# Wavelet and state-space image block with a quantised gated feed-forward layer

A Trainium2 kernel in raw Bass, and a series of changes to it. Each change is traced through the code, then its result is given.

The kernel handles the images in two halves: Haar bands, a state-space mixer and two normalisations come first, then a feed-forward layer on int8-range values held as bf16. Five queues run in one block. Sync and scalar issue the loads, the tensor engine does transposes and matmuls into eight PSUM banks, and scalar, vector and gpsimd normalise, quantise, activate and add. SBUF arenas are reused phase by phase, and the helper `own(half, k)` gives half 0 banks 4 to 7 and half 1 banks 0 to 3. All order between queues comes from counting semaphores with explicit waits. Warm-up matmuls fill the tensor engine's idle stretches, and nothing reads their results.

## The inputs

The reference program's inputs, by name, type and shape:

~~~text
x: float32 [8, 256, 256, 1]
L0_tok_Wa: float32 [1024, 1]
L0_tok_ba: float32 [1]
L0_tok_Wd1: float32 [3072, 3]
L0_tok_bd1: float32 [3]
L0_tok_Wd2: float32 [12288, 3]
L0_tok_bd2: float32 [3]
L0_tok_Wd3: float32 [49152, 3]
L0_tok_bd3: float32 [3]
L0_attn_A: float32 [64]
L0_attn_Wb: float32 [256, 64]
L0_attn_bb: float32 [64]
L0_attn_Wc: float32 [64, 256]
L0_attn_bc: float32 [256]
L0_attn_Wd: float32 [256, 256]
L0_attn_bd: float32 [256]
L0_attn_Wdelta: float32 [256, 64]
L0_attn_bdelta: float32 [64]
L0_ffn_clip_x: float32 [1]
L0_ffn_clip_down: float32 [1]
L0_ffn_w_gate: float32 [704, 256]
L0_ffn_w_up: float32 [704, 256]
L0_ffn_w_down: float32 [256, 704]
~~~

## The kernel

This version passes the check below. Parts that the changes do not touch are left out, as marked.

~~~python
from contextlib import ExitStack
import concourse.bass as bass
from concourse import mybir
def build_tower(nc, x, dot_weights, mixer_weights, channel_params, row_params, gate_rows, up_rows, down_rows, out):
    fp32, bf16, i16 = mybir.dt.float32, mybir.dt.bfloat16, mybir.dt.int16
    ALU, ACT, AX = mybir.AluOpType, mybir.ActivationFunctionType, mybir.AxisListType
    P = 128
    IMAGES, T, C, _ = x.shape
    HALVES = 2
    B = IMAGES // HALVES
    S = P // B
    R = T // S
    CH = C // P
    HID = P // 2
    INTER = down_rows.shape[2] - HID
    NT = INTER // P
    REST = INTER - NT * P
    TILES = NT + 1
    BLK = 512
    NBLK = HALVES * P * R // BLK
    TPB = BLK // P
    PAIR = B // 2 * T
    QMAX = 127.0
    EPS = 1e-5
    NW = 10
    A_, V_, H_, D_ = range(4)
    REF_ORDER = (H_, V_, D_)
    with ExitStack() as ctx:
        def sb(name, shape, dt=fp32):
            return ctx.enter_context(nc.sbuf_tensor(name, shape, dt))
        def sem(name):
            return ctx.enter_context(nc.semaphore(name))
        class Arena:
            def __init__(self, name, floats):
                self.tensor, self.floats, self.at = sb(name, [P, floats]), floats, 0
            def take(self, shape, dt=fp32, size=4):
                n = 1
                for k in shape[1:]:
                    n *= k
                words = n * size // 4
                v = self.tensor[0:shape[0], self.at:self.at + words]
                self.at += words
                assert self.at <= self.floats
                if dt != fp32:
                    v = v.bitcast(dt)
                names = "abcde"[:len(shape) - 1]
                sizes = dict(zip(names, shape[1:]))
                return v.rearrange(f"p ({' '.join(names)}) -> p {' '.join(names)}", **sizes) if len(names) > 1 else v
            def clear(self):
                self.at = 0
# ... lines 51 to 64 left out
        FIRST_LOADS = tuple(slice(r, r + R // 4) for r in range(0, R, R // 4))
# ... lines 66 to 132 left out
        xtop = sb("xtop", [P, 1])
        gmax1 = sb("gmax1", [P, 1])
        xscale = sb("xscale", [P, 1])
        xinv = sb("xinv", [P, 1])
        gscale = sb("gscale", [P, 2, TILES])
        state_mem.clear()
        xq_i = state_mem.take([P, HALVES, R, C], i16, 2)
        xq = state_mem.take([P, HALVES, R, C], bf16, 2)
        xqT = state_mem.take([P, NBLK, TPB, CH, P], bf16, 2)
        first_i = state_mem.take([P, CH, BLK], i16, 2)
        NU = NBLK * NT + NBLK // 2
        SIL, UPS = 5, 2
        silu = state_mem.take([P, SIL, BLK])
        early.clear()
        act = early.take([P, NU, BLK])
        wdn_i = early.take([P, CH, TILES * P], i16, 2)
        amax = sb("amax", [P, NU // 2])
        atop = sb("atop", [P, 1])
        amax1 = sb("amax1", [P, 1])
        ascale = sb("ascale", [P, 1])
        ainv = sb("ainv", [P, 1])
        raw.clear()
        act_i = raw.take([P, NU, BLK], i16, 2)
        up_s = raw.take([P, UPS, BLK])
        middle.clear()
        act_q = middle.take([P, NU, BLK], bf16, 2)
        WARM_NORM, WARM_PROJECT, WARM_FFN, WARM_DOWN, WARM_SCALE, WARM_FIRST = 2, 4, 8, 12, 3, 5
        NPAIR = HALVES * R // 2
        state_mem.clear()
        scaled = state_mem.take([P, 4, 2 * C])
        early.clear()
        res = early.take([P, NPAIR, 2 * C])
        bank = [ctx.enter_context(nc.psum_tensor(f"bank{n}", [P, 512], fp32)) for n in range(8)]
        OWN = [4, 0]
        def own(half, k):
            return bank[OWN[half] + k]
        def xn_bank(c):
            return bank[6 + c][:, :]
        DN_BANK = own(0, 1)
        def down_bank(n, i):
            return bank[0 if (n, i) == (NPAIR - 1, 1) else n]
        x_in = [sem(f"x_in{n}") for n in range(len(FIRST_LOADS) + 1)]
        wT_in = sem("wT_in")
        mixer_in, col_in, rows_sem = sem("mixer_in"), sem("col_in"), sem("rows_sem")
        gate_in, up_in, down_in = sem("gate_in"), sem("up_in"), sem("down_in")
        consts, pool_seq = sem("consts"), sem("pool_seq")
        ident_ready = sem("ident_ready")
# ... lines 180 to 196 left out
        wqT_in = [sem(f"wqT_in{kind}") for kind in range(3)]
        xqT_in = [sem(f"xqT_in{k}") for k in range(NBLK)]
        dn_row_ready = sem("dn_row_ready")
        diag_ready, dn_psum = sem("diag_ready"), sem("dn_psum")
        clip_e = sem("clip_e")
        xmax_ready, xinv_ready = sem("xmax_ready"), sem("xinv_ready")
        xtop_ready, xtops_psum = sem("xtop_ready"), sem("xtops_psum")
        atop_ready, atops_psum = sem("atop_ready"), sem("atops_psum")
        xqi_ready, gscale_ready = sem("xqi_ready"), sem("gscale_ready")
        first_ready = sem("first_ready")
        xq_ready, xqT_psum, xqT_ready = sem("xq_ready"), sem("xqT_psum"), sem("xqT_ready")
        gate_done, up_done, silu_ready, act_ready = sem("gate_done"), sem("up_done"), sem("silu_ready"), sem("act_ready")
        amax_ready, ainv_ready = sem("amax_ready"), sem("ainv_ready")
        up_out, pool_act_ready = sem("up_out"), sem("pool_act_ready")
        acti_ready, actq_ready = sem("acti_ready"), sem("actq_ready")
        down_done, scaled_ready, res_ready = sem("down_done"), sem("scaled_ready"), sem("res_ready")
        dve_res_ready, stored = sem("dve_res_ready"), sem("stored")
        class Steps:
            def __init__(self, engine, semaphore):
                self.engine, self.semaphore, self.n = engine, semaphore, 0
            def mark(self, instruction):
                self.n += 1
                instruction.then_inc(self.semaphore, 1)
                return self.n
            def wait(self, n):
                self.engine.wait_ge(self.semaphore, n)
            def link(self, instruction):
                self.wait(self.mark(instruction))
# ... lines 225 to 234 left out
        UNITS_BY_BLOCK = [sum(1 for _, k0, k1 in units if max(k0, k1 or 0) <= k) for k in range(NBLK)]
        QUANT_ORDER, BLOCK_DONE = [], {}
# ... lines 237 to 241 left out
        ROUND_ON_DVE = QUANT_ORDER[0:6:2] + QUANT_ORDER[7::3]
        GROUPS = ((1, 0), (0, 1))
        GROUP_ORDER = ((0, 1, 2, 3), (1, 0, 2, 3))
        LAST_ACT_ROWS = 5
        ACT_ROWS = (R // 2, R - 2)
        XN_FIRST = (0, ACT_ROWS[0])
        LATE_FIRST = (0, R - ACT_ROWS[0])
        XN_ALL, LATE_ALL = sum(ACT_ROWS), HALVES * R - sum(ACT_ROWS)
        POOL_PAIRS = (0, 1, 2, 3)
        BLOCKS_BY_UNIT = 2
        POOL_UNITS = range(1, NU - 2, 2)
        def pool_units(n):
            return sum(1 for u in range(n) if u in POOL_UNITS)
        def dve_units(n):
            return n - pool_units(n)
        block = ctx.enter_context(nc.Block())
        @block.sync
        def _(sp_eng):
            xv = x.rearrange("(h b) (s r) c o -> h (b s) r (c o)", h=HALVES, s=S)
            for n, rows in enumerate(FIRST_LOADS):
                sp_eng.dma_start(xt[0:P // 2, 0, rows, :], xv[0][0:P // 2, rows, :]).then_inc(x_in[n], 16)
            sp_eng.dma_start(wT[:, :], dot_weights).then_inc(wT_in, 16)
            sp_eng.dma_start(xt[:, 1, :, :], xv[1]).then_inc(x_in[-1], 16)
            sp_eng.dma_start(bias10[:, :], row_params[0:1, 2 * C:2 * C + NW]).then_inc(rows_sem, 16)
            sp_eng.dma_start(bias_rows[:, :], row_params[0, 0:2 * C].partition_broadcast(P)).then_inc(bias_in, 16)
            sp_eng.dma_start(cols[:, :], channel_params).then_inc(col_in, 16)
            sp_eng.dma_start(wg_f[:, :, :], gate_rows).then_inc(gate_in, 16)
            sp_eng.dma_start(wu_f[:, :, :], up_rows).then_inc(up_in, 16)
            sp_eng.dma_start(wdn_f[:, :, :], down_rows).then_inc(down_in, 16)
            sp_eng.dma_start(mixer_w[:, :], mixer_weights).then_inc(mixer_in, 16)
            sp_eng.wait_ge(wq_ready, 1)
            sp_eng.dma_start(wqT[:, 0:12, :], wg_q[:, :, :].rearrange("p t c -> p (t c)"), transpose=True).then_inc(wqT_in[0], 16)
            sp_eng.wait_ge(wq_ready, 2)
            sp_eng.dma_start(wqT[:, 12:24, :], wu_q[:, :, :].rearrange("p t c -> p (t c)"), transpose=True).then_inc(wqT_in[1], 16)
            sp_eng.wait_ge(wq_ready, 3)
            for c in range(CH):
                sp_eng.dma_start(wqT[:, 24 + c:36:CH, :], wdn_q[:, c, :], transpose=True).then_inc(wqT_in[2], 16)
            for k in range(1, NBLK):
                half, g = divmod(k, R // TPB)
                sp_eng.wait_ge(xq_ready, k)
                sp_eng.dma_start(xqT[:, k, :, :, :].rearrange("p i c n -> p (i c) n"),
                                 xq[:, half, g * TPB:(g + 1) * TPB, :].rearrange("p r c -> p (r c)"),
                                 transpose=True).then_inc(xqT_in[k], 16)
            ov = out.rearrange("(h b) (s q r) c -> h q (b s) (r c)", h=HALVES, s=S, r=2)
            on_dve = 0
            for n in range(NPAIR):
                for cut in ((slice(0, 2 * C),) if n < NPAIR - 1 else (slice(0, C), slice(C, 2 * C))):
                    if n in POOL_PAIRS:
                        sp_eng.wait_ge(res_ready, POOL_PAIRS.index(n) + 1)
                    else:
                        on_dve += 1
                        sp_eng.wait_ge(dve_res_ready, on_dve)
                    sp_eng.dma_start(ov[n // (R // 2)][n % (R // 2)][:, cut], res[:, n, cut]).then_inc(stored, 16)
            sp_eng.wait_ge(stored, 16 * (NPAIR + 1))
        @block.gpsimd
        def _(pool):
            seq = Steps(pool, pool_seq)
            seq.mark(nc.gpsimd.memset(ident[:, :], 0.0))
            seq.link(nc.gpsimd.memset(ones[:, :], 1.0))
            nc.gpsimd.affine_select(out=ident[:, :], in_=ident[:, :], compare_op=ALU.not_equal, fill=1.0, base=0,
                                    pattern=[[-1, P]], channel_multiplier=1).then_inc(ident_ready, 1)
            seq.link(nc.gpsimd.affine_select(out=same_image[:, :], in_=ones[:, :], compare_op=ALU.is_ge, fill=0.0,
                                             base=0, pattern=[[-S, B], [0, S]], channel_multiplier=1))
            nc.gpsimd.affine_select(out=same_image[:, :], in_=same_image[:, :], compare_op=ALU.is_ge, fill=0.0,
                                    base=S - 1, pattern=[[S, B], [0, S]], channel_multiplier=-1).then_inc(pool_seq, 1)
            seq.n += 1
            seq.link(nc.gpsimd.memset(own_strip[:, :], 0.0))
            for b in range(B):
                step = nc.gpsimd.affine_select(out=own_strip[:, :], in_=own_strip[:, :], compare_op=ALU.not_equal, fill=1.0,
                                               base=-S * b, pattern=[[-1, S]], channel_multiplier=1)
                if b == B - 1:
                    step.then_inc(own_ready, 1)
                else:
                    seq.link(step)
            for k, scale in enumerate((0.25, 0.0625, 0.015625, 0.015625)):
                seq.mark(nc.gpsimd.memset(level_scale[:, k:k + 1], scale))
            seq.mark(nc.gpsimd.memset(wabs[:, 2, CH:TILES], 1.0))
            seq.link(nc.gpsimd.memset(restart[:, :], 1.0))
            seq.link(nc.gpsimd.memset(restart[:, 0:PAIR:T], 0.0))
            for half in range(HALVES):
                seq.link(nc.gpsimd.memset(edn[:, half, 0:PAIR:T], 1.0))
            nc.gpsimd.memset(eps[:, :], EPS).then_inc(consts, 1)
            def add_bias(half):
                pool.wait_ge(hT_ready, half + 1)
                for n in range(R // 2):
                    rows = h[:, half, 2 * n:2 * n + 2, :]
                    nc.gpsimd.tensor_tensor(rows, rows, bias.unsqueeze(1).to_broadcast([P, 2, C]),
                                            ALU.add).then_inc(biased, 1)
            def clamp_weights(kind):
                pool.wait_ge(wi_ready, kind + 1)
                src, dst = ((wg_i, wg_q), (wu_i, wu_q), (wdn_i, wdn_q))[kind]
                nc.gpsimd.tensor_scalar(dst[:, :, :], src[:, :, :], QMAX, -QMAX - 1.0, ALU.min, ALU.max).then_inc(wq_ready, 1)
            pool.wait_ge(bias_in, 16)
            pool.wait_ge(stats_ready, 1)
            bias = bias_rows[:, 0:C]
            seq.link(nc.gpsimd.tensor_tensor(bias, bias, bias_rows[:, C:2 * C], ALU.add))
            for half in range(HALVES):
                pool.wait_ge(xn_ready, XN_FIRST[half] + ACT_ROWS[half])
                pool.wait_ge(xn_late_ready, LATE_FIRST[half] + R - ACT_ROWS[half])
                if half == 1:
                    clamp_weights(0)
                add_bias(half)
            clamp_weights(1)
            clamp_weights(2)
            for m, u in enumerate(POOL_UNITS):
                pool.wait_ge(silu_ready, u + 1)
                pool.wait_ge(up_out, m + 1)
                nc.gpsimd.tensor_tensor(act[:, u, :], up_s[:, m % UPS, :], silu[:, u % SIL, :],
                                        ALU.mult).then_inc(pool_act_ready, 1)
            for n in POOL_PAIRS:
                half, g = divmod(n, R // 2)
                pool.wait_ge(scaled_ready, POOL_PAIRS.index(n) + 1)
                nc.gpsimd.tensor_tensor(res[:, n, :], scaled[:, n % 4, :],
                                        h[:, half, 2 * g:2 * g + 2, :].rearrange("p r c -> p (r c)"),
                                        ALU.add).then_inc(res_ready, 1)
        @block.tensor
        def _(pe):
            def transpose(dst, src, eye):
                return nc.tensor.transpose(dst, src, eye)
            def keep_warm(count, into):
                for _ in range(count):
                    nc.tensor.matmul(into[:, :], ident16[:, :], restart[:, 0:PAIR // 2].bitcast(bf16), start=True, stop=True)
            def spread(dst, column):
                return transpose(dst, column.to_broadcast([P, P]), ident[:, :])
# ... lines 366 to 427 left out
            def down_scales_spread():
                pe.wait_ge(diag_ready, 1)
                for c in range(CH):
                    last = nc.tensor.matmul(DN_BANK[:, c * P:(c + 1) * P], ones[:, :], diag[:, c, :],
                                            start=True, stop=True)
                last.then_inc(dn_psum, 1)
            def xn_transposed(half, g):
                for c in range(CH):
                    for i in range(4):
# ... lines 437 to 439 left out
                        else:
                            pe.wait_ge(xn_ready, XN_FIRST[half] + r + 1)
                        last = transpose(own(half, 2 * g + c)[:, i * P:(i + 1) * P],
                                         xn[:, half, r, c * P:(c + 1) * P], ident[:, :])
# ... lines 444 to 455 left out
            MIX = [2, 3, 0, 1]
# ... lines 457 to 467 left out
            def mix_state(half, banks):
                pe.wait_ge(hT_ready, half + 1)
                for n in banks:
                    for i in range(2):
                        dst = own(half, MIX[n])[:, i * C:(i + 1) * C]
                        for pair in range(2):
                            p = slice(pair * HID, (pair + 1) * HID)
                            last = nc.tensor.matmul(dst[p, :], hT[p, half, 2 * n + i::R], wc_t[p, :], start=False,
                                                    stop=True, skip_group_check=True)
                    last.then_inc(mix_done, 1)
            def first_block_transposed():
                pe.wait_ge(xn_ready, XN_ALL + TPB)
                pe.wait_ge(mix_added, R)
                for c in range(CH):
                    for i in range(TPB):
                        last = transpose(xn_bank(c)[:, i * P:(i + 1) * P], xn[:, 0, i, c * P:(c + 1) * P], ident[:, :])
                    last.then_inc(xqT_psum, 1)
            def gate_up(u):
                t, k0, k1 = units[u]
                k = max(k0, k1 or 0)
                if u == 0:
                    pe.wait_ge(xqT_ready, CH)
                    pe.wait_ge(wqT_in[0], 16)
                    pe.wait_ge(wqT_in[1], 16)
                if u == 2:
                    pe.wait_ge(dn_row_ready, 1)
                if k and t == 0:
                    pe.wait_ge(xqT_in[k], 16)
                for kind, done in ((0, gate_done), (1, up_done)):
                    if u >= 3:
                        if kind == 0:
                            pe.wait_ge(silu_ready, u - 2)
                        elif u - 3 in POOL_UNITS:
                            pe.wait_ge(up_out, pool_units(u - 2))
                        else:
                            pe.wait_ge(act_ready, dve_units(u - 2))
                    dst = bank[2 * (u % 3) + kind]
                    for n, k in enumerate((k0,) if k1 is None else (k0, k1)):
                        for c in range(CH):
                            w = wqT[:, 12 * kind + 2 * t + c, :]
                            if k1 is None:
                                last = nc.tensor.matmul(dst[:, :], w, xqT[:, k, :, c, :], start=(c == 0), stop=(c == CH - 1))
                            else:
                                last = nc.tensor.matmul(dst[n * REST:(n + 1) * REST, :], w[:, 0:REST],
                                                        xqT[:, k, :, c, :], start=(c == 0), stop=(c == CH - 1))
                    last.then_inc(done, 1)
# ... lines 514 to 529 left out
            def down(n):
                pe.wait_ge(actq_ready, BLOCK_DONE[2 * n // TPB])
                for i in range(2):
                    if (n, i) == (NPAIR - 1, 1):
                        pe.wait_ge(scaled_ready, 1)
                    for t in range(TILES):
                        last = down_tile(n, i, t, start=(t == 0), stop=(t == NT))
                    if i == 1 or n == NPAIR - 1:
                        last.then_inc(down_done, 1)
            pe.wait_ge(ident_ready, 1)
            pe.wait_ge(x_in[0], 32)
            for _ in range(10):
                nc.tensor.matmul(own(0, 0)[:, 0:P], ident[:, :], ident[:, :], start=True, stop=True)
            for m in range(3):
                bands_transposed(0, m)
            finest_dots(0, 0)
            finest_dots(0, 1)
            bands_transposed(0, 3)
            finest_dots(0, 2)
            coarse_dots(0)
# ... lines 550 to 568 left out
            xn_transposed(1, GROUPS[1][0])
            mix_direct(0, (3,))
            xn_transposed(1, GROUPS[1][1])
            projections(1)
            mix_state(0, range(R // 2))
            mix_direct(1, range(R // 2))
            mix_state(1, range(R // 2))
            pe.wait_ge(mix_added, R // 2)
            down_scales_spread()
            first_block_transposed()
            pe.wait_ge(xmax_ready, 1)
            keep_warm(WARM_FFN, own(1, 3))
            pe.wait_ge(xtop_ready, 1)
            spread(own(1, 2)[:, 0:P], xtop[:, 0:1]).then_inc(xtops_psum, 1)
            keep_warm(WARM_FIRST, own(1, 3))
            for u in range(NU):
                gate_up(u)
            keep_warm(WARM_DOWN, bank[6])
            pe.wait_ge(atop_ready, 1)
            spread(bank[6][:, 0:P], atop[:, 0:1]).then_inc(atops_psum, 1)
            pe.wait_ge(wqT_in[2], 16 * CH)
            keep_warm(WARM_SCALE, bank[7])
            for k in range(BLOCKS_BY_UNIT):
                down_block(k)
# ... lines 593 to 595 left out
        def _(sc):
            seq = Steps(sc, act_seq)
            def coefficients():
                sc.wait_ge(col_in, 16)
                seq.mark(nc.scalar.activation(acol[:, 3:4], cols[:, 0:1], ACT.Relu))
                seq.link(nc.scalar.activation(acol[:, 0:1], cols[:, 0:1], ACT.Abs))
                seq.link(nc.scalar.activation(acol[:, 1:2], acol[:, 0:1], ACT.Exp, scale=-1.0))
                nc.scalar.activation(sig[:, 0, :], cols[:, 3:5], ACT.Exp, scale=-1.0).then_inc(clip_e, 1)
                nc.scalar.activation(acol[:, 2:3], acol[:, 1:2], ACT.Ln, bias=1.0).then_inc(acol_parts, 1)
            def bands_out(half, groups):
                for m in groups:
                    sc.wait_ge(bT_psum[half], m + 1)
                    g = GROUP_ORDER[half][m]
                    nc.scalar.activation(bandT[:, half, 4 * g:4 * g + 4, :].rearrange("p n q -> p (n q)"),
                                         own(half, m)[:, :], ACT.Copy).then_inc(bT_ready[half], 1)
            def haar_level_out(n):
                sc.wait_ge(haar_psum, n)
                size = (R * C) >> (2 * n)
                nc.scalar.activation(band[n][:, 1, :, :].rearrange("p b m -> p (b m)"), own(0, n + 1)[:, 0:size],
                                     ACT.Copy).then_inc(haar_out, 1)
            def softmax_exp(half):
                sc.wait_ge(z_ready, half + 1)
                nc.scalar.activation(ez[:, half, :], zc[:, half, :], ACT.Exp).then_inc(ez_ready, 1)
            def scale_vertical(half, levels):
                sc.wait_ge(wts_ready, half + 1)
                for n in levels:
                    nc.scalar.activation(vband[n][:, half, :], band[n][:, half, V_, :], ACT.Copy,
                                         scale=wts[:, half, 3 * n + 1:3 * n + 2]).then_inc(v_ready, 1)
            def quantise_weights(kind):
                if kind == 0:
                    sc.wait_ge(winv_ready, 1)
                if kind < 2:
                    for t in range(TILES):
# ... lines 629 to 634 left out
            def down_scales_out():
                sc.wait_ge(dn_psum, 1)
                nc.scalar.activation(dn_row[:, :], DN_BANK[:, 0:C], ACT.Copy).then_inc(dn_row_ready, 1)
            def inverse_std(norm, half):
                sc.wait_ge(stats_ready, norm * HALVES + half + 1)
                seq.link(nc.scalar.activation(var[:, norm, half, :], stats[:, norm, half, :, 2], ACT.Ln, bias=eps[:, :],
                                              scale=1.0 / C))
                nc.scalar.activation(rstd[:, norm, half, :], var[:, norm, half, :], ACT.Exp, scale=-0.5).then_inc(rstd_ready, 1)
            def normalise(norm, half, rows):
                sc.wait_ge(nmr_ready, norm * HALVES + half + 1)
                for r in rows:
                    nc.scalar.activation(xn[:, half, r, :], h[:, half, r, :], ACT.Identity,
                                         bias=nmr[:, norm, half, r:r + 1],
                                         scale=rstd[:, norm, half, r:r + 1]).then_inc(xn_ready, 1)
            def xn_out(half, parts):
                for m in parts:
                    g = GROUPS[half][m]
                    for c in range(CH):
                        k = 2 * g + c
                        sc.wait_ge(xnT_psum, 4 * half + 2 * m + c + 1)
                        nc.scalar.activation(xnT[:, half, c, 4 * g * P:4 * (g + 1) * P], own(half, k)[:, :],
                                             ACT.Copy).then_inc(xnT_ready, 1)
            def softplus(half):
                sc.wait_ge(proj_done, 2 * half + 1)
                z = own(half, 0)[:, :].rearrange("p (r q) -> p q r", r=R)
                images = lambda v: v[:, half, :].rearrange("p (q r) -> p q r", r=R)
# ... lines 661 to 663 left out
                seq.link(nc.scalar.activation(za[:, half, :], za[:, half, :], ACT.Exp, scale=-1.0))
                nc.scalar.activation(sp[:, half, :], za[:, half, :], ACT.Ln, bias=1.0).then_inc(sp_ready, 1)
            def decays(half):
                sc.wait_ge(alog_ready, half + 1)
                v = lambda t: t[:, half, :].rearrange("p (a t) -> p a t", t=T)
                nc.scalar.activation(v(edn)[:, :, 1:T], v(alog)[:, :, 0:T - 1], ACT.Exp, scale=-1.0).then_inc(edn_ready, 1)
                nc.scalar.activation(eup[:, half, :], alog[:, half, :], ACT.Exp).then_inc(eup_ready, 1)
            xv = x.rearrange("(h b) (s r) c o -> h (b s) r (c o)", h=HALVES, s=S)
            for n, rows in enumerate(FIRST_LOADS):
                sc.dma_start(xt[P // 2:P, 0, rows, :], xv[0][P // 2:P, rows, :]).then_inc(x_in[n], 16)
            nc.scalar.preload_act_table_set("natural_log_exp_and_others")
            sc.wait_ge(own_ready, 1)
            for level, (lo, hi) in enumerate(((0, 3), (3, 6), (6, NW))):
                nc.scalar.activation(strip_mask[:, lo:hi, :], own_strip[:, :].unsqueeze(1).to_broadcast([P, hi - lo, S]),
                                     ACT.Copy, scale=0.5 ** (level + 1)).then_inc(mask_ready, 1)
            sc.wait_ge(ident_ready, 1)
            nc.scalar.activation(minus_ident[:, :], ident[:, :], ACT.Copy, scale=-1.0).then_inc(minus_ready, 1)
            bands_out(0, range(4))
            coefficients()
# ... lines 683 to 688 left out
            bands_out(1, (3,))
            sc.wait_ge(consts, 1)
            inverse_std(0, 0)
            normalise(0, 0, range(ACT_ROWS[0] - 1))
# ... lines 693 to 706 left out
            decays(1)
            quantise_weights(1)
            quantise_weights(2)
            inverse_std(1, 0)
            normalise(1, 0, range(R))
            down_scales_out()
            inverse_std(1, 1)
            normalise(1, 1, range(LAST_ACT_ROWS))
            nc.scalar.preload_act_table_set("silu_and_others")
            sc.wait_ge(xqT_psum, 2)
            sc.wait_ge(xinv_ready, 1)
            nc.scalar.activation(first_i[:, 1, :], xn_bank(1), ACT.Copy, scale=xinv[:, :]).then_inc(first_ready, 1)
            nc.scalar.activation(xq_i[:, 0, TPB:R, :], xn[:, 0, TPB:R, :], ACT.Copy, scale=xinv[:, :]).then_inc(xqi_ready, 1)
            sc.wait_ge(gscale_ready, 1)
            for u, (t, k0, k1) in enumerate(units):
                sc.wait_ge(gate_done, u + 1)
                if u >= SIL:
                    if u - SIL in POOL_UNITS:
                        sc.wait_ge(pool_act_ready, pool_units(u - SIL + 1))
                    else:
                        sc.wait_ge(act_ready, dve_units(u - SIL + 1))
                nc.scalar.activation(silu[:, u % SIL, :], bank[2 * (u % 3)][:, :], ACT.Silu,
                                     scale=gscale[:, 0, t:t + 1]).then_inc(silu_ready, 1)
                if u in POOL_UNITS:
                    sc.wait_ge(up_done, u + 1)
                    m = pool_units(u)
                    if m >= UPS:
                        sc.wait_ge(pool_act_ready, m - UPS + 1)
                    nc.scalar.activation(up_s[:, m % UPS, :], bank[2 * (u % 3) + 1][:, :], ACT.Copy,
                                         scale=gscale[:, 1, t:t + 1]).then_inc(up_out, 1)
            sc.wait_ge(ainv_ready, 1)
            for u in QUANT_ORDER:
                if u not in ROUND_ON_DVE:
                    nc.scalar.activation(act_i[:, u, :], act[:, u, :], ACT.Copy, scale=ainv[:, :]).then_inc(acti_ready, 1)
        @block.vector
        def _(dve):
            seq = Steps(dve, dve_seq)
            tt, ts, stt = nc.vector.tensor_tensor, nc.vector.tensor_scalar, nc.vector.scalar_tensor_tensor
            def analyse_level(n, half):
# ... lines 746 to 748 left out
                def across(src, rr):
                    tt(lh[:, 0, rr, :], src[:, rr, 0::2], src[:, rr, 1::2], ALU.add)
                    return seq.mark(tt(lh[:, 1, rr, :], src[:, rr, 0::2], src[:, rr, 1::2], ALU.subtract))
                def down(first, end):
                    for op, lo in ((ALU.subtract, H_), (ALU.add, A_)):
                        for k in range(2):
                            last = tt(dst[:, lo + k, first // 2:end // 2, :], lh[:, k, first:end:2, :],
                                      lh[:, k, first + 1:end:2, :], op)
                    return last
                if n == 0:
                    for loaded, rr in zip(x_in[:-1], FIRST_LOADS):
                        dve.wait_ge(loaded, 32)
                        step = across(xt[:, half, :, :], rr)
                        if rr.stop in (R // 2, R):
                            seq.wait(step)
                            last = down(rr.stop - R // 2, rr.stop)
                else:
                    src = band[n - 1][:, half, A_, :].rearrange("p (r c) -> p r c", r=rows)
                    seq.wait(across(src, slice(0, rows)))
                    last = down(0, rows)
                last.then_inc(bands[half], 1)
                dve.wait_ge(bands[half], n + 1)
            def across_second():
                dve.wait_ge(x_in[-1], 16)
                tt(lohi[0][:, 0, :, :], xt[:, 1, :, 0::2], xt[:, 1, :, 1::2], ALU.add)
                return seq.mark(tt(lohi[0][:, 1, :, :], xt[:, 1, :, 0::2], xt[:, 1, :, 1::2], ALU.subtract))
            def down_second(op, lo):
                dst = band[0][:, 1, :, :].rearrange("p b (r c) -> p b r c", c=C // 2)
                for k in range(2):
                    last = tt(dst[:, lo + k, :, :], lohi[0][:, k, 0::2, :], lohi[0][:, k, 1::2, :], op)
                return last
            def own_strips(half):
# ... lines 781 to 785 left out
                seq.link(tt(picked[:, half, :, :].rearrange("p j s -> p (j s)"), own(half, 0)[:, 0:NW * S],
                            strip_mask[:, :, :].rearrange("p j s -> p (j s)"), ALU.mult))
                nc.vector.tensor_reduce(part[:, half, :], picked[:, half, :, :], AX.X, ALU.add).then_inc(part_ready, 1)
            def shifted_logits(half):
                dve.wait_ge(logits_done, half + 1)
# ... lines 791 to 796 left out
            def band_weights(half):
# ... lines 798 to 804 left out
                tt(wts[:, half, :].rearrange("p (l j) -> p l j", j=3), e9,
                   rscl[:, half, 0:3].unsqueeze(2).to_broadcast([P, 3, 3]), ALU.mult).then_inc(wts_ready, 1)
                dve.wait_ge(wts_ready, half + 1)
                seq.mark(ts(avg3[:, half, :], band[2][:, half, A_, :], rscl[:, half, 3:4], None, ALU.mult))
# ... lines 809 to 825 left out
            def moments(norm, half, n):
                last = nc.vector.bn_stats(stats[:, norm, half, 2 * n:2 * n + 2, :].rearrange("p r k -> p (r k)"),
                                          h[:, half, 2 * n:2 * n + 2, :].rearrange("p r c -> p c r"))
                if n == R // 2 - 1:
                    last.then_inc(stats_ready, 1)
            def centre(norm, half):
                dve.wait_ge(rstd_ready, norm * HALVES + half + 1)
                stt(nmr[:, norm, half, :], stats[:, norm, half, :, 1], -1.0, rstd[:, norm, half, :],
                    ALU.mult, ALU.mult).then_inc(nmr_ready, 1)
            def normalise_rows(norm, half, rows):
                dve.wait_ge(nmr_ready, norm * HALVES + half + 1)
                for r in rows:
                    ts(xn[:, half, r, :], h[:, half, r, :], rstd[:, norm, half, r:r + 1], nmr[:, norm, half, r:r + 1], ALU.mult,
                       ALU.add).then_inc(xn_late_ready, 1)
            def rate():
                dve.wait_ge(acol_parts, 1)
                seq.link(tt(acol[:, 4:5], acol[:, 2:3], acol[:, 3:4], ALU.add))
                ts(acol[:, 4:5], acol[:, 4:5], -1.0, None, ALU.mult).then_inc(acol_ready, 1)
            def clip_scales():
                dve.wait_ge(clip_e, 1)
                seq.link(ts(sig[:, 1, :], sig[:, 0, :], 1.0, None, ALU.add))
                seq.link(nc.vector.reciprocal(sig[:, 2, :], sig[:, 1, :]))
                seq.link(ts(sig[:, 2, :], sig[:, 2, :], 1.0 / QMAX, None, ALU.mult))
# ... lines 849 to 864 left out
            def step_size(half):
                dve.wait_ge(sp_ready, half + 1)
                dve.wait_ge(relu_ready, half + 1)
                tt(delta[:, :], relu[:, half, :], sp[:, half, :], ALU.add).then_inc(delta_ready, 1)
# ... lines 869 to 889 left out
            def add_mix(half, pairs):
                for n in pairs:
                    dve.wait_ge(mix_done, half * R // 2 + n + 1)
                    dve.wait_ge(biased, half * R // 2 + n + 1)
                    rows = h[:, half, 2 * n:2 * n + 2, :].rearrange("p r c -> p (r c)")
                    tt(rows, own(half, (2, 3, 0, 1)[n])[:, :], rows, ALU.add).then_inc(mix_added, 1)
                    dve.wait_ge(mix_added, half * R // 2 + n + 1)
                    moments(1, half, n)
            def maximum(half, k, rows):
                return nc.vector.tensor_reduce(xmax[:, k:k + 1], xn[:, half, rows, :].rearrange("p r c -> p (r c)"), AX.X,
                                               ALU.max, apply_absolute_value=True)
# ... lines 901 to 941 left out
            add_mix(1, range(R // 2))
            dve.wait_ge(xn_ready, XN_ALL + R)
            maximum(0, 0, slice(0, R // 2)).then_inc(xmax_ready, 1)
            centre(1, 1)
            normalise_rows(1, 1, range(LAST_ACT_ROWS, R))
            dve.wait_ge(xn_late_ready, LATE_ALL + R - LAST_ACT_ROWS)
            maximum(1, 1, slice(LAST_ACT_ROWS, R)).then_inc(xmax_ready, 1)
            maximum(0, 4, slice(R // 2, R)).then_inc(xmax_ready, 1)
            for k, rows in ((2, slice(0, 3)), (3, slice(3, LAST_ACT_ROWS))):
                dve.wait_ge(xn_ready, XN_ALL + R + rows.stop)
                maximum(1, k, rows).then_inc(xmax_ready, 1)
            dve.wait_ge(xmax_ready, 5)
            nc.vector.tensor_reduce(xtop[:, :], xmax[:, :], AX.X, ALU.max).then_inc(xtop_ready, 1)
            dve.wait_ge(xtops_psum, 1)
            seq.link(nc.vector.tensor_reduce(gmax1[:, :], own(1, 2)[:, 0:P], AX.X, ALU.max))
            seq.link(tt(xscale[:, :], gmax1[:, :], sig[:, 2, 0:1], ALU.mult))
            nc.vector.reciprocal(xinv[:, :], xscale[:, :]).then_inc(xinv_ready, 1)
            dve.wait_ge(xinv_ready, 1)
            def quantise_input(k):
                half, g = divmod(k, R // TPB)
                rows = slice(g * TPB, (g + 1) * TPB)
                if k == 1:
                    dve.wait_ge(xqi_ready, 1)
                else:
                    seq.link(ts(xq_i[:, half, rows, :], xn[:, half, rows, :], xinv[:, 0:1], None, ALU.mult))
                ts(xq[:, half, rows, :], xq_i[:, half, rows, :], QMAX, -QMAX - 1.0, ALU.min, ALU.max).then_inc(xq_ready, 1)
            def first_block_clamped(c):
                ts(xqT[:, 0, :, c, :], first_i[:, c, :].rearrange("p (i n) -> p i n", i=TPB), QMAX, -QMAX - 1.0,
                   ALU.min, ALU.max).then_inc(xqT_ready, 1)
            dve.wait_ge(xqT_psum, 1)
            seq.link(ts(first_i[:, 0, :], xn_bank(0), xinv[:, 0:1], None, ALU.mult))
            first_block_clamped(0)
            ts(gscale[:, :, :], wscale[:, 0:2, :], xscale[:, 0:1], None, ALU.mult).then_inc(gscale_ready, 1)
            dve.wait_ge(first_ready, 1)
            first_block_clamped(1)
            quantise_input(1)
            dve.wait_ge(gscale_ready, 1)
            quantise_input(2)
            def pair_maximum(m):
                dve.wait_ge(act_ready, dve_units(2 * m + 2))
                if pool_units(2 * m + 2):
                    dve.wait_ge(pool_act_ready, pool_units(2 * m + 2))
                nc.vector.tensor_reduce(amax[:, m:m + 1], act[:, 2 * m:2 * m + 2, :].rearrange("p a t -> p (a t)"),
                                        AX.X, ALU.max, apply_absolute_value=True).then_inc(amax_ready, 1)
            for u, (t, k0, k1) in enumerate(units):
                if u not in POOL_UNITS:
                    dve.wait_ge(silu_ready, u + 1)
                    dve.wait_ge(up_done, u + 1)
                    stt(act[:, u, :], bank[2 * (u % 3) + 1][:, :], gscale[:, 1, t:t + 1], silu[:, u % SIL, :],
                        ALU.mult, ALU.mult).then_inc(act_ready, 1)
                if u == 0:
                    quantise_input(3)
# ... lines 994 to 996 left out
            dve.wait_ge(amax_ready, NU // 2)
            nc.vector.tensor_reduce(atop[:, :], amax[:, :], AX.X, ALU.max).then_inc(atop_ready, 1)
            dve.wait_ge(atops_psum, 1)
            seq.link(nc.vector.tensor_reduce(amax1[:, :], bank[6][:, 0:P], AX.X, ALU.max))
            seq.link(tt(ascale[:, :], amax1[:, :], sig[:, 2, 1:2], ALU.mult))
            nc.vector.reciprocal(ainv[:, :], ascale[:, :]).then_inc(ainv_ready, 1)
            dve.wait_ge(ainv_ready, 1)
            def clamp(u):
                ts(act_q[:, u, :], act_i[:, u, :], QMAX, -QMAX - 1.0, ALU.min, ALU.max).then_inc(actq_ready, 1)
            def residual(n, first, tiles):
                half, g = divmod(n, R // 2)
# ... lines 1008 to 1018 left out
            def slot_free(n):
                if n >= 4 and n - 4 in POOL_PAIRS:
                    dve.wait_ge(res_ready, POOL_PAIRS.index(n - 4) + 1)
            def scaled_pair(n):
                dve.wait_ge(down_done, n + 1)
                slot_free(n)
                residual(n, 0, 2)
# ... lines 1026 to 1050 left out
def laid_out(i):
    import numpy as np
    P, C, HID = 128, 256, 64
# ... lines 1054 to 1061 left out
    def by_channel(w):
        return np.asarray(w).reshape(2, P, -1).transpose(1, 0, 2).reshape(P, -1)
    mixer_weights = np.concatenate([by_channel(i["L0_attn_Wdelta"]), by_channel(i["L0_attn_Wb"]),
                                    by_channel(i["L0_attn_Wd"]), np.tile(np.asarray(i["L0_attn_Wc"]), (2, 1))], 1)
    per_channel = [np.tile(np.asarray(i[n]), P // len(i[n]))
                   for n in ("L0_attn_A", "L0_attn_bb", "L0_attn_bdelta", "L0_ffn_clip_x", "L0_ffn_clip_down")]
    rows = [np.asarray(i[n]) for n in ("L0_attn_bc", "L0_attn_bd", "L0_tok_bd3", "L0_tok_bd2", "L0_tok_bd1", "L0_tok_ba")]
    def by_tile(w):
        w = np.asarray(w)
        return np.concatenate([w, w[-HID:]]).reshape(-1, P, C).transpose(1, 0, 2)
    down = np.asarray(i["L0_ffn_w_down"])
    down = np.concatenate([down, down[:, -HID:]], 1).reshape(2, P, -1).transpose(1, 0, 2)
    return {"x": np.asarray(i["x"]), "dot_weights": dot_weights, "mixer_weights": mixer_weights,
            "channel_params": np.stack(per_channel, 1), "row_params": np.tile(np.concatenate(rows), (3, 1)),
            "gate_rows": by_tile(i["L0_ffn_w_gate"]), "up_rows": by_tile(i["L0_ffn_w_up"]), "down_rows": down}
def kernel(**inputs):
# ... lines 1078 to 1082 left out
    for name, a in laid_out(inputs).items():
        a = np.ascontiguousarray(a)
        arrays[f"in_{name}"] = a
        args.append(nc.dram_tensor(f"in_{name}", a.shape, mybir.dt.from_np(a.dtype), kind="ExternalInput").ap())
    shape = inputs["x"].shape[:3]
    args.append(nc.dram_tensor("out", shape, mybir.dt.float32, kind="ExternalOutput").ap())
# ... lines 1089 to 1091 left out
~~~

## The check

Each version is built for the chip and then run in the instruction-level simulator with its race detector on. The run must end, and the outputs must be finite and agree with the reference within bounds. A version can fail by a data race (a PSUM bank conflict among them), a semaphore race, a deadlock, NaN or inf, wrong values, a read of memory that it has not written, or a refusal by the build. The simulator fills memory that was never written with NaN and refuses most reads of bytes that still belong to an earlier tile.

## Change 1, to the kernel above

~~~diff
--- before.py
+++ after.py
@@ -156,7 +156,7 @@
         up_s = raw.take([P, UPS, BLK])
         middle.clear()
         act_q = middle.take([P, NU, BLK], bf16, 2)
-        WARM_NORM, WARM_PROJECT, WARM_FFN, WARM_DOWN, WARM_SCALE, WARM_FIRST = 2, 4, 8, 12, 3, 5
+        WARM_NORM, WARM_PROJECT, WARM_FFN, WARM_DOWN, WARM_SCALE, WARM_FIRST = 2, 4, 8, 12, 3, 8
         NPAIR = HALVES * R // 2
         state_mem.clear()
         scaled = state_mem.take([P, 4, 2 * C])
@@ -575,12 +575,12 @@
             mix_state(1, range(R // 2))
             pe.wait_ge(mix_added, R // 2)
             down_scales_spread()
-            first_block_transposed()
             pe.wait_ge(xmax_ready, 1)
             keep_warm(WARM_FFN, own(1, 3))
             pe.wait_ge(xtop_ready, 1)
             spread(own(1, 2)[:, 0:P], xtop[:, 0:1]).then_inc(xtops_psum, 1)
-            keep_warm(WARM_FIRST, own(1, 3))
+            keep_warm(WARM_SCALE, own(1, 3))
+            first_block_transposed()
             for u in range(NU):
                 gate_up(u)
             keep_warm(WARM_DOWN, bank[6])
~~~

The change moves first_block_transposed() from before the wait on xmax_ready to after the spread of xtop, runs keep_warm with WARM_SCALE ahead of it, and sets WARM_FIRST to 8. Two things are to be checked: whether add_mix has finished reading own(1, 2) and own(1, 3) before spread and keep_warm write them, and whether the waits on xtops_psum, xinv_ready and xqT_psum form no cycle.

`add_mix(1, range(R // 2))` reads `own(1, (2, 3, 0, 1)[n])`, so bank[2] at n = 0 and bank[3] at n = 1. After each add it runs `dve.wait_ge(mix_added, half * R // 2 + n + 1)`, which ends at 4 + 3 + 1 = 8. Only then does the vector queue issue `maximum(0, 0, slice(0, R // 2)).then_inc(xmax_ready, 1)`. The tensor queue waits for `xmax_ready` before keep_warm writes bank[3], and spread writes bank[2] later still, so both reads have finished.

The five maxima need `xn_ready` up to 10 + 8 + 5 = 23. The scalar queue issues those normalise rows ahead of `sc.wait_ge(xqT_psum, 2)`, so `xtop_ready` rises and spread marks `xtops_psum`. The vector queue then produces `xinv_ready` before it waits for `xqT_psum`. The transposes follow three warm matmuls (`WARM_FIRST` has no caller left) and need `xn_ready` at 14 and `mix_added` at 8, both already met. They raise `xqT_psum` to 2, after which both scalar waits hold. The chain runs one way and closes no circle.

Verdict: it passes the check.

Result: the version passed the check.

## Change 2, on top of change 1

~~~diff
--- before.py
+++ after.py
@@ -575,12 +575,12 @@
             mix_state(1, range(R // 2))
             pe.wait_ge(mix_added, R // 2)
             down_scales_spread()
+            first_block_transposed()
             pe.wait_ge(xmax_ready, 1)
             keep_warm(WARM_FFN, own(1, 3))
             pe.wait_ge(xtop_ready, 1)
             spread(own(1, 2)[:, 0:P], xtop[:, 0:1]).then_inc(xtops_psum, 1)
-            keep_warm(WARM_SCALE, own(1, 3))
-            first_block_transposed()
+            keep_warm(WARM_FIRST, own(1, 3))
             for u in range(NU):
                 gate_up(u)
             keep_warm(WARM_DOWN, bank[6])
@@ -953,7 +953,7 @@
             dve.wait_ge(xmax_ready, 5)
             nc.vector.tensor_reduce(xtop[:, :], xmax[:, :], AX.X, ALU.max).then_inc(xtop_ready, 1)
             dve.wait_ge(xtops_psum, 1)
-            seq.link(nc.vector.tensor_reduce(gmax1[:, :], own(1, 2)[:, 0:P], AX.X, ALU.max))
+            seq.link(nc.vector.tensor_reduce(gmax1[:, :], own(0, 2)[:, 0:P], AX.X, ALU.max))
             seq.link(tt(xscale[:, :], gmax1[:, :], sig[:, 2, 0:1], ALU.mult))
             nc.vector.reciprocal(xinv[:, :], xscale[:, :]).then_inc(xinv_ready, 1)
             dve.wait_ge(xinv_ready, 1)
~~~

The change puts first_block_transposed() back before the wait on xmax_ready, runs keep_warm with WARM_FIRST after the spread, and reduces gmax1 from own(0, 2). Two things are to be checked: whether xn_bank(0) and xn_bank(1) keep the transposed rows until first_i is computed from them, and whether the bank that gmax1 is reduced from is the one into which spread wrote xtop.

`xn_bank(c)` is `bank[6 + c]`, and first_block_transposed fills both banks after `pe.wait_ge(mix_added, R)`. The spread writes bank[2], keep_warm writes bank[3], and gate_up writes `bank[2 * (u % 3) + kind]`, banks 0 to 5. `gate_up(0)` also waits for `xqT_ready` at 2, which follows both reads into first_i. The transposed rows stay intact.

`OWN = [4, 0]` makes `own(1, 2)` bank[2], where spread puts xtop. The reduction names `own(0, 2)`, which is bank[4 + 2] = bank[6], the same bank as `xn_bank(0)`. The wait on `xtops_psum` still orders the read: the Trainium skill's TensorE page says matmuls complete in program order, so the earlier transposes are done. What it reads is `xn[:, 0, 0, 0:P]` transposed.

Each partition of gmax1 is therefore the signed maximum of one channel over 128 positions, in place of the maximum of |xn| over everything. xscale differs between partitions and xinv is wrong, so quantised inputs clamp at `QMAX` and gscale rescales by unrelated factors. The output values are wrong.

Verdict: it gives wrong values.

Result: the version gave wrong values.

~~~text
output 0 (8, 256, 256): relative error 1.008e+00 (under 2e-2 is asked for); farthest at (4, 182, 110): 315.12335205078125 for 45.230690002441406
~~~

## Change 3, to the kernel above

~~~diff
--- before.py
+++ after.py
@@ -259,7 +259,8 @@
         def _(sp_eng):
             xv = x.rearrange("(h b) (s r) c o -> h (b s) r (c o)", h=HALVES, s=S)
             for n, rows in enumerate(FIRST_LOADS):
-                sp_eng.dma_start(xt[0:P // 2, 0, rows, :], xv[0][0:P // 2, rows, :]).then_inc(x_in[n], 16)
+                if n % 2 == 0:
+                    sp_eng.dma_start(xt[:, 0, rows, :], xv[0][:, rows, :]).then_inc(x_in[n], 16)
             sp_eng.dma_start(wT[:, :], dot_weights).then_inc(wT_in, 16)
             sp_eng.dma_start(xt[:, 1, :, :], xv[1]).then_inc(x_in[-1], 16)
             sp_eng.dma_start(bias10[:, :], row_params[0:1, 2 * C:2 * C + NW]).then_inc(rows_sem, 16)
@@ -278,7 +279,7 @@
                 sp_eng.dma_start(wqT[:, 24 + c:36:CH, :], wdn_q[:, c, :], transpose=True).then_inc(wqT_in[2], 16)
             for k in range(1, NBLK):
                 half, g = divmod(k, R // TPB)
-                sp_eng.wait_ge(xq_ready, k)
+                sp_eng.wait_ge(xq_ready, k + 1)
                 sp_eng.dma_start(xqT[:, k, :, :, :].rearrange("p i c n -> p (i c) n"),
                                  xq[:, half, g * TPB:(g + 1) * TPB, :].rearrange("p r c -> p (r c)"),
                                  transpose=True).then_inc(xqT_in[k], 16)
~~~

The change makes the sync queue load all partitions of xt for even n only, and raises its wait before each transposing load of xqT to xq_ready at k + 1. Two things are to be checked: whether every x_in[n] reaches the 32 its waiters expect with all of xt loaded, and whether xq_ready reaches k + 1 for every k in the loop.

For n = 0 and 2 the sync queue now writes `xt[:, 0, rows, :]`, all 128 partitions. The scalar queue still runs `sc.dma_start(xt[P // 2:P, 0, rows, :], xv[0][P // 2:P, rows, :]).then_inc(x_in[n], 16)` for all four n. At n = 0 both write partitions 64 to 127 of rows 0 and 1, each as its queue's first load with no wait ahead. The Trainium skill's DMA page leaves only a waited completion semaphore to order such copies. `x_in[0]` reaches 32, but neither write waits on it, so this is a data race. Both copies carry the same source bytes, so either order would leave the same data there, but the order is still open.

For n = 1 and 3 only the scalar load remains: `x_in[1]` stops at 16 while `dve.wait_ge(loaded, 32)` wants 32, and partitions 0 to 63 are not loaded. At the second place, `quantise_input(1)`, `(2)` and `(3)` mark `xq_ready` three times, while k = 3 now waits for 4. Both are stalls behind waits; the overlapping loads are issued before any wait and are met first.

Verdict: it fails with a data race.

Result: the version failed with a data race.

~~~text
RaceCondition: Single-core race (core 0)
WRITE(early) without proper synchronization with prior op WRITE(early) that updates x_in0 to 16, but this WRITE only waited on x_in0 >= 0. Both are SDMA packets (numbered per (queue, engine) ring, over the whole run, in the order their producers registered them): prior is packets on HWDGE queue of SP (qSPDynamicHW) engines 0,1,2,3,4,5,6,7,8,9,10,11,12,13,14,15 (#0 on engine 0); current is packets on HWDGE queue of Activation (qActDynamicHW) engines 0,1,2,3,4,5,6,7,8,9,10,11,12,13,14,15 (#0 on engine 0): different DMA queues, and nothing but a waited semaphore orders packets across queues. Reme [cut]
[cut]
~~~

## Change 4, to the kernel above

~~~diff
--- before.py
+++ after.py
@@ -575,12 +575,12 @@
             mix_state(1, range(R // 2))
             pe.wait_ge(mix_added, R // 2)
             down_scales_spread()
-            first_block_transposed()
             pe.wait_ge(xmax_ready, 1)
             keep_warm(WARM_FFN, own(1, 3))
             pe.wait_ge(xtop_ready, 1)
             spread(own(1, 2)[:, 0:P], xtop[:, 0:1]).then_inc(xtops_psum, 1)
-            keep_warm(WARM_FIRST, own(1, 3))
+            keep_warm(WARM_SCALE, own(1, 3))
+            first_block_transposed()
             for u in range(NU):
                 gate_up(u)
             keep_warm(WARM_DOWN, bank[6])
~~~

The change moves first_block_transposed() to just before the gate_up loop, after the spread of xtop, and replaces keep_warm(WARM_FIRST, own(1, 3)) with keep_warm(WARM_SCALE, own(1, 3)). Two things are to be checked: whether the tensor engine reaches the spread without needing anything that follows xtops_psum, and whether bank[6] and bank[7] hold the transposed xn, undisturbed, until first_i is computed from them.

Ahead of the spread the tensor queue waits for `mix_added` at 4, `diag_ready`, `xmax_ready` at 1 and `xtop_ready`. `xtop_ready` needs five maxima, which wait for `xn_ready` at 18, 21 and 23 and for `xn_late_ready` from the vector queue's own rows. The scalar queue issues `normalise(1, 0, range(R))` and `normalise(1, 1, range(LAST_ACT_ROWS))` before `sc.wait_ge(xqT_psum, 2)`. Nothing here follows `xtops_psum`, so the spread is reached. The first maximum also follows the wait for `mix_added` at 8, so banks 2 and 3 are free for spread and keep_warm.

The transposes keep `pe.wait_ge(mix_added, R)`, so add_mix has read bank[6] and bank[7] for half 0. Vector takes bank[6] after `xqT_psum` 1, while PE can be writing only bank[7], and scalar takes bank[7] after 2, when the transposes into both banks are done. `gate_up(0)` waits for `xqT_ready` at 2, marked by clamps that read the finished first_i. The 22 units write only banks 0 to 5, and `keep_warm(WARM_DOWN, bank[6])` comes after them. Both banks stay undisturbed for as long as they are read.

Verdict: it passes the check.

Result: the version passed the check.
